# A change to a kernel

A Trainium2 kernel in Tile for eight cores. Each change is traced through the code before it is run; then its result is given, and at the end why.

## The inputs

From the reference program:

~~~python
kernel_name = 'mk_adj_preln_d1_adj_r2_a017d9'
_drawn_inputs = setup_float32
def setup_float32(seed: int=0):
    np.random.seed(seed)
    _w = jnp.asarray
    def _rec_inputs():
        import jax
        import jax.numpy as jnp
        _gk = jax.random.key(0)
        x = -0.0002928 + 1 * jax.random.normal(jax.random.fold_in(_gk, 1), (8192, 256), jnp.float32)
        _w = (1.0 + jnp.arange(8192, dtype=jnp.float32)) ** (-0.5)
        _w = _w / _w.mean()
        _pij = jnp.clip(0.000244141 * _w[:, None] * _w[None, :], 0.0, 1.0)
        _a = jax.random.uniform(jax.random.fold_in(_gk, 2), (8192, 8192)) < _pij
        _a = jnp.logical_or(_a, jnp.eye(8192, dtype=bool))
        _af = _a.astype(jnp.float32)
        _af = _af * jax.random.uniform(jax.random.fold_in(_gk, 3), (8192, 8192), jnp.float32, 0.05, 1)
        adj = _af
        return (x, adj)
    x, adj = _rec_inputs()
    def _L0_gnn_setup():
        import jax, jax.numpy as jnp
        import numpy as np
        EPS = 1e-08
        key = jax.random.key(0)
        k1, k2, k3, k4 = jax.random.split(key, 4)
        N, IN, OUT = (4096, 256, 256)
        x = jax.random.normal(k1, (N, IN), dtype=jnp.float32)
        adj = jax.random.uniform(k2, (N, N), dtype=jnp.float32)
        W = jax.random.normal(k3, (OUT, IN), dtype=jnp.float32) * (1.0 / np.sqrt(IN))
        b = jax.random.normal(k4, (OUT,), dtype=jnp.float32) * 0.01
        return {'x': x, 'adj': adj, 'W': W, 'b': b}
    _L0_gnn_all = _L0_gnn_setup()
    _L0_gnn_in = {k: v for k, v in _L0_gnn_all.items() if k in ('W', 'b')}
    del _L0_gnn_all
    return {'x': x, 'adj': adj, 'L0_gnn_W': _L0_gnn_in['W'], 'L0_gnn_b': _L0_gnn_in['b']}
def setup_float32(seed=0):
    import zlib
    import numpy as np
    out = dict(_drawn_inputs(seed))
    spreads = {}
    factors = {'L0_gnn_b': 7.393}
    for name, (base, spread) in spreads.items():
        noise = np.random.default_rng([zlib.crc32(name.encode()), seed]).standard_normal(out[name].shape)
        drawn = base * np.exp(spread * noise) if base else spread * noise
        out[name] = jnp.asarray(drawn.astype(out[name].dtype))
    for name, factor in factors.items():
        out[name] = (out[name] * factor).astype(out[name].dtype)
    return out
def setup_inputs():
    return {k: jnp.asarray(v).astype(jnp.bfloat16) for k, v in setup_float32(0).items()}
~~~

## The kernel

This version passes the check below.

~~~python
from concourse import mybir
import concourse.bass as bass
from concourse.masks import make_identity
from concourse.libnrt import ArmIdentity, PhysicalAddress
from concourse.replica_groups import get_dma_mask_from_physical
BF = mybir.dt.bfloat16
F32 = mybir.dt.float32
AF = mybir.ActivationFunctionType
ALU = mybir.AluOpType
ENG = mybir.EngineType
D = 256
NK = 8
NU = 16
GROUP = [list(range(8))]
ARMS = 128
PROMPT = (5, 6, 7, 8, 9)
NPE = 5
STEPS = [(u, None) for u in range(5)] + [(5, 0), (5, 1), (6, None), (7, 0), (7, 1), (8, 0), (9, 0), (8, 1), (9, 1),
                                         (10, None), (11, 0), (11, 1), (12, None), (13, 0), (13, 1), (14, None),
                                         (15, 0), (15, 1)]
FINAL = {u: s for s, (u, A) in enumerate(STEPS)}
PLACE = [(0, 0), (1, 0), (2, 0), (0, 0), (1, 0), (2, 0), (2, 1), (0, 0), (1, 0), (1, 1), (2, 0), (0, 0), (2, 1), (0, 1),
         (1, 0), (2, 0), (2, 1), (0, 0), (1, 0), (1, 1), (2, 0), (0, 0), (0, 1)]
DEFER = {4: 0, 6: 0}
SLOT = [0, 1, 2, 3, 4, 5, 6, 7, 8, 9, 10, 10, 11, 11, 11, 11]
PREP = {0: 0.9, 1: 0.6, 2: 0.3, 3: 0.6, 4: 0.3, 5: 0.6}
def input_shard_spec():
    rows = (("core_a", "core_b", "hbm"), None)
    return {"adj": rows, "x": rows}
def plan():
    load = [5.6, 9.2, 13.4, 17.3, 21.2, 23.5, 25.0, 28.9, 31.0, 32.7, 35.0, 36.9, 39.2, 41.5, 45.3, 47.5, 49.3, 53.0,
            54.9, 57.0, 60.8, 63.1, 64.7]
    t_z = [load[FINAL[u]] + (5.6 if u < NPE else 5.0 if u in PROMPT else 8.0) for u in range(NU)]
    t_z = [max(t_z[v] for v in range(NU) if SLOT[v] == SLOT[u]) for u in range(NU)]
    t_tr = {}
    for s, (u, A) in enumerate(STEPS):
        for half in range(2) if A is None else [A]:
            t_tr[u // 2, half] = load[s] + (2.8 if u < 2 else 1.7 if A == 0 else 2.3 if u < NPE else 3.5 if A is None else 3.5)
    events = [(load[FINAL[u]] + 0.95, 1.2, ("sum", u)) for u in range(NPE)]
    events += [(load[FINAL[u]] + 2.2, c, ("prep", u)) for u, c in PREP.items()]
    events.sort()
    todo = {m: list(range(NU)) for m in range(NK)}
    begun = set()
    items = [[] for _ in STEPS]
    t, s, c = 5.5, 0, 0.526
    while any(todo.values()):
        while s + 1 < len(STEPS) and load[s + 1] - 1.0 <= t and not any(e[2][1] <= STEPS[s][0] and FINAL[e[2][1]] <= s for e in events):
            s += 1
        if events and events[0][0] <= t + 0.5 * c:
            t0, cost, item = events.pop(0)
            items[s].append(item)
            t = max(t, t0) + cost
            continue
        best = None
        for m in range(NK):
            if not todo[m] or (m % 2 and m - 1 not in begun):
                continue
            u = todo[m][0]
            if t_tr[m, u // 8] > t or t_z[u] > t:
                continue
            left = len(todo[m]) if t < t_z[NU - 1] else 1000 - (m // 2 + 4 * (m % 2))
            if best is None or left > best[0]:
                best = (left, m, u)
        if best is None:
            if 0 < s <= FINAL[11]:
                items[s].append(None)
            t += 0.16
            continue
        _, m, u = best
        todo[m].pop(0)
        begun.add(m)
        items[s].append((m, u))
        t += c
    return items
def kernel(tc, ins, outs):
    nc = tc.nc
    adj, x, W, bvec = ins["adj"], ins["x"], ins["L0_gnn_W"], ins["L0_gnn_b"]
    out = outs[0]
    items = plan()
    pid = nc.sync.partition_id()
    phys = {ArmIdentity(k, n=ARMS).logical: k for k in range(ARMS)}
    with tc.sbuf_pool(name="res", bufs=1) as res, \
         tc.sbuf_pool(name="junkp", bufs=1) as junkp, \
         tc.sbuf_pool(name="work", bufs=2) as work, \
         tc.psum_pool(name="accp", bufs=1) as accp, \
         tc.psum_pool(name="psp", bufs=1) as psp, \
         tc.manual_schedule(engines={ENG.PE, ENG.DVE, ENG.Activation, ENG.SP, ENG.Pool}):
        prep_pool = tc.sbuf_pool(name="prep", bufs=1)
        prep = prep_pool.__enter__()
        adjT = [res.tile([128, 32, 128], F32, name=f"adjT{k}") for k in range(NK)]
        adjB = [t[:].bitcast(BF).rearrange("p b (i t) -> p b i t", t=2) for t in adjT]
        zr = [res.tile([128, 2, 2, D], BF, name=f"zr{u}") for u in range(NU)]
        natb = [res.tile([128, 2, 2048], BF, name=f"nat{i}") for i in range(3)]
        acc = [accp.tile([128, 2, D], F32, name=f"acc{m}") for m in range(4)]
        xh = [res.tile([128, 2, D], BF, name=f"x{h}") for h in range(4)]
        xs = [xh[k // 2][:, k % 2] for k in range(NK)]
        z0s = [res.tile([128, D], BF, name=f"z0_{k}") for k in range(NK)]
        dis = res.tile([128, NK], F32, name="dis")
        adj_q = adj[:, :].rearrange("i (a c) -> a i c", a=4)
        def load_step(s):
            (u, A), (j, half) = STEPS[s], PLACE[s]
            for I in range(2):
                rows = slice(64 * u + 32 * I, 64 * u + 32 * I + 32)
                if A is None:
                    for a in range(4):
                        nc.sync.dma_start(out=natb[j][32 * a:32 * a + 32, I], in_=adj[rows, 2048 * a:2048 * a + 2048])
                else:
                    for h in range(2):
                        c0, c1 = 1024 * h + 512 * A, 1024 * half + 512 * h
                        nc.sync.dma_start(out=natb[j][:, I, c1:c1 + 512], in_=adj_q[:, rows, c0:c0 + 512])
        x_v = x[:, :].rearrange("(h k p) d -> h p k d", p=128, k=2)
        w_nat = prep.tile([128, 2, D], BF, name="w_nat")
        b_bc = res.tile([128, D], BF, name="b_bc")
        nc.sync.dma_start(out=xh[0][:], in_=x_v[0])
        nc.scalar.dma_start(out=w_nat[:], in_=W[:, :].rearrange("(o p) d -> p o d", p=128))
        nc.scalar.dma_start(out=xh[1][:], in_=x_v[1])
        load_step(0)
        nc.sync.dma_start(out=xh[2][:], in_=x_v[2])
        load_step(1)
        nc.sync.dma_start(out=xh[3][:], in_=x_v[3])
        load_step(2)
        eps5 = res.tile([128, 1], F32, name="eps5")
        nc.vector.memset(eps5[:], 1e-5)
        eps8 = res.tile([128, 1], F32, name="eps8")
        nc.vector.memset(eps8[:], 1e-8)
        warm = res.tile([128, 1], F32, name="warm")
        nc.scalar.activation(warm[:], eps5[:], AF.Sqrt)
        ident = prep.tile([128, 128], BF, name="ident")
        make_identity(nc, ident[:])
        m32 = res.tile([128, 32], BF, name="m32")
        with nc.allow_low_precision(reason="zeros and ones"):
            nc.vector.tensor_reduce(m32[:], ident[:].rearrange("p (b i) -> p i b", b=4),
                                    axis=mybir.AxisListType.X, op=ALU.add)
        wT = prep.tile([128, 2, D], BF, name="wT")
        wps = psp.tile([128, 2, D], BF, name="tp")
        for ii in range(2):
            for o in range(2):
                nc.tensor.transpose(wps[:, ii, 128 * o:128 * o + 128], w_nat[:, o, 128 * ii:128 * ii + 128], ident[:])
        nc.scalar.copy(wT[:], wps[:])
        rstd = [res.tile([128, 2], F32, name=f"rstd{p}") for p in range(4)]
        mv = res.tile([128, 2, 2], F32, name="mv")
        st = res.tile([128, 2, 6], F32, name="st")
        nm = [res.tile([128, 2], F32, name=f"nm{p}") for p in range(4)]
        sv = [res.tile([128, 2], F32, name=f"sv{p}") for p in range(4)]
        ys, tps, yTs, zps = {}, {}, {}, {}
        def junk_act(n, rows=slice(0, 128)):
            return junkp.tile([128, 2048], mybir.dt.uint8, name="ja")[rows, 0:n]
        def prep_n(p, j):
            nc.scalar.activation(junk_act(D), xh[p][:, j], AF.Copy, scale=-1.0 / D, accum_out=nm[p][:, j:j + 1])
        def prep_v(p, j):
            nc.scalar.activation(junk_act(D), xh[p][:, j], AF.Square, bias=nm[p][:, j:j + 1],
                                 accum_out=sv[p][:, j:j + 1])
        def prep_q(p):
            nc.scalar.activation(rstd[p][:], sv[p][:], AF.Sqrt, bias=eps5[:], scale=1.0 / D)
        def prep_r(p):
            nc.vector.reciprocal(rstd[p][:], rstd[p][:])
        def prep_y(p, j):
            k = 2 * p + j
            ys[k] = prep.tile([128, D], BF, name="y", bufs=4)
            if p:
                nc.scalar.activation(ys[k][:], xs[k], AF.Relu, bias=nm[p][:, j:j + 1])
            else:
                nc.vector.tensor_scalar(ys[k][:], xs[k], mv[:, j, 0:1], 0.0, op0=ALU.subtract, op1=ALU.max)
        def prep_t(p):
            tp = tps[p] = psp.tile([128, 2, 2, 128], BF, name="tp")
            for j in range(2):
                for ii in range(2):
                    nc.tensor.transpose(tp[:, j, ii], ys[2 * p + j][:, 128 * ii:128 * ii + 128], ident[:])
        def prep_c(p):
            yTs[p] = prep.tile([128, 2, 2, 128], BF, name="yT")
            nc.scalar.copy(yTs[p][:], tps[p][:])
        def prep_m(p):
            zps[p] = psp.tile([128, 2, D], F32, name=f"zp{p % 2}")
            for j in range(2):
                for ii in range(2):
                    nc.tensor.matmul(zps[p][:, j], lhsT=yTs[p][:, j, ii], rhs=wT[:, ii], start=ii == 0, stop=ii == 1)
        def prep_z(k):
            nc.scalar.activation(z0s[k][:], zps[k // 2][:, k % 2], AF.Copy, scale=rstd[k // 2][:, k % 2:k % 2 + 1])
        for j in range(2):
            nc.vector.bn_stats(st[:, j], xs[j])
        for j in range(2):
            nc.vector.bn_aggr(mv[:, j], st[:, j])
        for j in range(2):
            prep_y(0, j)
        nc.scalar.activation(rstd[0][:], mv[:, :, 1], AF.Sqrt, bias=eps5[:], scale=1.0)
        prep_r(0)
        prep_t(0)
        prep_c(0)
        for j in range(2):
            prep_n(1, j)
            prep_v(1, j)
        for j in range(2):
            prep_y(1, j)
        dve_fill = {1: [(prep_r, 1)], 3: [(prep_r, 2)], 4: [(prep_r, 3)]}
        pe_fill = {0: [(prep_m, 0), (prep_t, 1)], 1: [(prep_m, 1)], 2: [(prep_t, 2)], 3: [(prep_m, 2)], 4: [(prep_t, 3)],
                   5: [(prep_m, 3)]}
        stats = {p: [(f, p, j) for f in (prep_n, prep_v) for j in range(2)] for p in range(2, 4)}
        relus = {p: [(prep_y, p, j) for j in range(2)] for p in range(2, 4)}
        act_fill = {0: [(prep_z, 1), (prep_q, 1), (prep_c, 1)], 1: stats[2] + relus[2] + [(prep_q, 2)],
                    2: [(prep_z, 2), (prep_z, 3), (prep_c, 2)] + stats[3],
                    3: relus[3] + [(prep_q, 3), (prep_z, 4), (prep_z, 5)], 4: [(prep_c, 3)], 9: [(prep_z, 6)],
                    11: [(prep_z, 7)]}
        parts = [res.tile([128, 2, 2], F32, name=f"parts{i}") for i in range(6)]
        for ps in parts:
            nc.gpsimd.memset(ps[:], 0.0)
        def run(table, u):
            for f, *args in table.get(u, []):
                f(*args)
        idle = acc[3][:, 0]
        started = [False] * NK
        def unit_product(m, u):
            bank = acc[m // 2]
            for b in range(2):
                for t in range(2):
                    st_ = (m % 2 == 0) and not started[m]
                    started[m] = True
                    nc.tensor.matmul(bank[:, m % 2], lhsT=adjB[m][:, 2 * u + b, :, t], rhs=zr[u][:, b, t],
                                     start=st_, stop=u == NU - 1 and b == 1 and t == 1, skip_group_check=True)
        gats = {}
        split = {u for u, A in STEPS if A is not None}
        def parts_of(u):
            return parts[u % 4] if u in split else parts[4 + u % 2]
        sqs = {}
        rs = psp.tile([128, D], F32, name="rs")
        deg5 = res.tile([128, 1], F32, name="deg5")
        def sum_rows(u):
            for c in range(0, 2048, D):
                for I in range(2):
                    r0 = 64 * (u % 2) + 32 * I
                    nc.tensor.matmul(rs[r0:r0 + 32], lhsT=m32[:], rhs=natb[PLACE[FINAL[u]][0]][:, I, c:c + D],
                                     start=c == 0, stop=c == 2048 - D, skip_group_check=True)
        def gather(u):
            ps = parts_of(u)
            gat = gats[u] = work.tile([32, 4, 4], F32, name="gat")
            eng = nc.vector if u in PROMPT else nc.gpsimd
            for q in range(4):
                eng.tensor_copy(gat[:, q], ps[32 * q:32 * q + 32].rearrange("p i j -> p (i j)"))
        def root(u):
            if u < NPE:
                rows = slice(64 * (u % 2), 64 * (u % 2) + 64)
                nc.scalar.activation(junk_act(D, rows), rs[rows], AF.Copy, accum_out=deg5[rows])
                sq = sqs[u] = work.tile([128, 1], F32, name="sq")
                nc.scalar.activation(sq[rows], deg5[rows], AF.Sqrt, bias=eps8[rows], scale=1.0)
            else:
                deg = work.tile([32, 2], F32, name="deg")
                nc.vector.tensor_reduce(deg[:], gats[u][:].rearrange("p q (i j) -> p i q j", i=2),
                                        axis=mybir.AxisListType.XY, op=ALU.add)
                sq = sqs[u] = work.tile([32, 2], F32, name="sq2")
                nc.scalar.activation(sq[:], deg[:], AF.Sqrt, bias=eps8[0:32], scale=1.0)
        def invert(u):
            k, b0 = u // 2, 64 * (u % 2)
            if u < NPE:
                nc.vector.reciprocal(dis[b0:b0 + 64, k:k + 1], sqs[u][b0:b0 + 64])
            else:
                for I in range(2):
                    nc.vector.reciprocal(dis[b0 + 32 * I:b0 + 32 * I + 32, k:k + 1], sqs[u][:, I:I + 1])
        with tc.collective(replica_groups=GROUP, shared_outs=[z[:] for z in zr], sems=SLOT[-1] + 2) as cc:
            sems = cc.sems
            def send(u):
                k, b0 = u // 2, 64 * (u % 2)
                z = z0s[k]
                nc.vector.tensor_scalar(z[b0:b0 + 64], z0s[k][b0:b0 + 64], dis[b0:b0 + 64, k:k + 1], None,
                                        op0=ALU.mult)
                for t in range(2):
                    n = cc.remote_dma_broadcast_einops(
                        zr[u][:, :, t], z[b0 + t:b0 + 64:2], remote_sem=sems[SLOT[u]], local_sem=sems[-1],
                        repeat="R (b q) f -> S (R q) b f", sizes=dict(q=16))
                if u == NU - 1 or SLOT[u] != SLOT[u + 1]:
                    mine = [v for v in range(NU) if SLOT[v] == SLOT[u]]
                    cc.wait_inc(sems[SLOT[u]], 2 * len(mine) * n, acquire=[zr[v][:] for v in mine])
            def freed_by(s):
                whole = STEPS[s][1] is None
                return max((FINAL[STEPS[r][0]] if STEPS[r][0] < NPE else r for r in range(s) if PLACE[r][0] == PLACE[s][0] and
                            (whole or STEPS[r][1] is None or PLACE[r] == PLACE[s])), default=-1)
            pending, loaded = None, 3
            for _ in range(10):
                nc.tensor.matmul(idle, lhsT=ident[:], rhs=xs[0], start=True, stop=True, skip_group_check=True)
            for s, (u, A) in enumerate(STEPS):
                k, h = u // 2, u % 2
                j, half = PLACE[s]
                nat, ps = natb[j], parts_of(u)
                def act_sum(I, i, c0, c1):
                    nc.scalar.activation(junk_act(c1 - c0), nat[:, I, c0:c1], AF.Copy, accum_out=ps[:, I, i:i + 1])
                def dve_sum(I, i, c0, c1):
                    jd = junkp.tile([128, 1024], BF, name="jd")
                    nc.vector.tensor_scalar(jd[:, 0:c1 - c0], nat[:, I, c0:c1], 1.0, None, op0=ALU.mult, op1=ALU.add,
                                            accum_out=ps[:, I, i:i + 1])
                def transpose(I):
                    n, c0, b0 = (32, 0, 0) if A is None else (16, 1024 * half, 16 * A)
                    src = nat[:, I, c0:c0 + 64 * n].bitcast(F32).rearrange("p (h b q) -> p b h q", h=2, q=16)
                    nc.vector.transpose(adjT[k][:, b0:b0 + n, 64 * h + 32 * I:64 * h + 32 * I + 32], src)
                final = s == FINAL[u]
                prompt = final and u in PROMPT
                c0 = 1024 * half
                if u < NPE:
                    for I in range(2):
                        transpose(I)
                        if not I:
                            run(dve_fill, u)
                elif A is None:
                    act_sum(0, 0, 0, 2048)
                    transpose(0)
                    if pending is not None:
                        root(pending)
                    act_sum(1, 0, 0, 1024)
                    dve_sum(1, 1, 1024, 2048)
                    if pending is not None:
                        invert(pending)
                        send(pending)
                    transpose(1)
                else:
                    act_sum(0, A, c0, c0 + 1024)
                    transpose(0)
                    if pending in DEFER:
                        invert(pending)
                        send(pending)
                    (dve_sum if A or u == 9 else act_sum)(1, A, c0, c0 + 1024)
                    if not prompt:
                        transpose(1)
                    if pending is not None and pending not in DEFER:
                        root(pending)
                        invert(pending)
                        send(pending)
                pending = None
                for item in items[s]:
                    if item is None:
                        nc.tensor.matmul(idle, lhsT=ident[:], rhs=wT[:, 0], start=True, stop=True, skip_group_check=True)
                    elif item[0] == "sum":
                        v = item[1]
                        sum_rows(v)
                        root(v)
                        if v == 0:
                            run(pe_fill, 0)
                            prep_z(0)
                        if v not in DEFER:
                            invert(v)
                            send(v)
                    elif item[0] == "prep":
                        if item[1]:
                            run(pe_fill, item[1])
                    elif s < len(STEPS) - 1:
                        unit_product(*item)
                if final:
                    run(act_fill, u)
                if u == 10 and final:
                    prep_pool.__exit__(None, None, None)
                    recv_pool = tc.sbuf_pool(name="recvp", bufs=1)
                    recvp = recv_pool.__enter__()
                    extra = [recvp.tile([128, 7, D], BF, name=f"extra{i}") for i in range(2)]
                if final and u >= NPE:
                    gather(u)
                if prompt:
                    root(u)
                    if A is not None:
                        transpose(1)
                    if u not in DEFER:
                        invert(u)
                        send(u)
                if final and (u in DEFER or u >= NPE and not prompt):
                    pending = u
                while loaded < len(STEPS) and freed_by(loaded) <= s:
                    load_step(loaded)
                    loaded += 1
                if s == len(STEPS) - 3:
                    nc.sync.dma_start(out=b_bc[:], in_=bvec[:].unsqueeze(0).to_broadcast([128, D]))
            root(NU - 1)
            invert(NU - 1)
            send(NU - 1)
            cc.wait_inc(sems[-1], 2 * NU * nc.gpsimd.remote_dma_broadcast_local_sem_inc, block_collective=True)
        for m in range(NK):
            nc.vector.tensor_tensor(out=xs[m], in0=xs[m], in1=b_bc[:], op=ALU.add)
        recv = [natb[m // 2][:, m % 2, 0:7 * D].rearrange("p (r f) -> p r f", r=7) for m in range(6)] \
            + [e[:] for e in extra]
        with tc.collective(replica_groups=GROUP, shared_outs=[n[:] for n in natb] + [e[:] for e in extra],
                           sems=NK + 1) as cc:
            sems = cc.sems
            done = [0] * NK
            for lst in items[:-1]:
                for item in lst:
                    if item and isinstance(item[0], int):
                        done[item[0]] += 1
            order = []
            for m, v in items[-1]:
                unit_product(m, v)
                done[m] += 1
                if done[m] == NU:
                    order.append(m)
                    nc.vector.scalar_tensor_tensor(out=xs[m], in0=acc[m // 2][:, m % 2], scalar=dis[:, m:m + 1],
                                                   in1=xs[m], op0=ALU.mult, op1=ALU.add)
            for arm in tc.SwitchCoreId([ENG.Pool], n=ARMS):
                rank = arm.logical % 8
                dst = phys[arm.logical - rank]
                pa_ = ArmIdentity(dst, n=ARMS).pa
                if rank:
                    for m in order:
                        mask = get_dma_mask_from_physical(int(arm), dst)
                        cc.remote_dma(recv[m][:, rank - 1], xs[m], remote_sem=sems[m], local_sem=sems[NK],
                                      pid=pa_.pnc, routing_id=pa_.rid, dma_engine_mask=mask)
                    cc.wait_inc(sems[NK], NK * bin(mask).count("1"), block_collective=True)
                else:
                    n = 0
                    for r in range(1, 8):
                        n += bin(get_dma_mask_from_physical(phys[arm.logical + r], int(arm))).count("1")
                    cc.wait_entry_barrier(synchronizes=[recv[order[0]]])
                    for m in order:
                        cc.wait_inc(sems[m], n, acquire=[recv[m]])
            out_v = out[:, :].rearrange("(r m p) d -> m p r d", r=8, m=NK)
            with tc.If(pid == 0):
                for m in order:
                    nc.sync.dma_start(out=out_v[m, :, 0], in_=xs[m])
                    nc.sync.dma_start(out=out_v[m, :, 1:8], in_=recv[m])
        recv_pool.__exit__(None, None, None)
~~~

## The check

Each version is built for the chip and then run in the instruction-level simulator with its race detector on. The run must end, and the outputs must be finite and agree with the reference within bounds. A version can fail by a data race, a semaphore race, a deadlock, NaN or inf, wrong values, a read of memory that it has not written, or a refusal by the build. The simulator fills memory that was never written with NaN and refuses most reads of bytes that still belong to an earlier tile. Tile gives a tile its slot at its first write; tiles of one tag take their slots in the order in which the code first writes them, while other ready work may be reordered; a deadlock over slots is found when the kernel is built.

## Change 1, to the kernel above

~~~diff
--- before.py
+++ after.py
@@ -13,8 +13,8 @@
 NU = 16
 GROUP = [list(range(8))]
 ARMS = 128
-PROMPT = (5, 6, 7, 8, 9)
-NPE = 5
+PROMPT = (7, 8, 9)
+NPE = 7
 STEPS = [(u, None) for u in range(5)] + [(5, 0), (5, 1), (6, None), (7, 0), (7, 1), (8, 0), (9, 0), (8, 1), (9, 1),
                                          (10, None), (11, 0), (11, 1), (12, None), (13, 0), (13, 1), (14, None),
                                          (15, 0), (15, 1)]
@@ -297,6 +297,9 @@
                         transpose(I)
                         if not I:
                             run(dve_fill, u)
+                            if pending is not None:
+                                invert(pending)
+                                send(pending)
                 elif A is None:
                     act_sum(0, 0, 0, 2048)
                     transpose(0)
~~~

### Trace

1. Hunk by hunk.
- Constants: `PROMPT` loses 5 and 6, and `NPE` goes from 5 to 7. This touches `plan()` (`t_z`, `t_tr`, sum events), `freed_by`, `gather`, `root`, `invert`, PSUM tile `rs`, `deg5`, tags `sq`/`sq2`/`gat`, and `parts`.
- Loop: the `u < NPE` branch gains `invert(pending)` and `send(pending)` after `transpose(0)`. It touches `dis`, `z0s`, `zr` and `sems[SLOT[u]]`.

2. Is a split unit legal for `sum_rows`? Unit 5 is steps 5 and 6, with places (2,0) and (2,1). Step 5 fills columns 0:1024 of `natb[2]`, step 6 fills 1024:2048, and partitions are 32a+i in both load forms. `sum_rows(5)` reads `natb[PLACE[FINAL[5]][0]]` = `natb[2]`, columns 0:2048, so it covers 4×2048 = 8192 columns per row. `m32` folds partitions mod 32. Rows go to `rs[64:96]` and `rs[96:128]`; `start` at c=0 opens each quadrant. Unit 6 reads `natb[0]` whole and writes `rs[0:64]`. The values are right.

3. Are the sums emitted at the right step? Sum 5 has time 25.0+0.95 = 25.95. Step 6 opens at t≥24.0 once prep 4 (23.4) is popped, and s stays at 6 while sum 5 or prep 5 (27.2) remains. So sum 5 is in `items[6]`. Sum 6 is at 29.85; s=7 opens at 27.9 and holds until it pops, so it is in `items[7]`.

4. Is the buffer overwritten before the sum? Load 10 goes to (2,0): `freed_by(10)` takes r=5, now `FINAL[5]` = 6 instead of 5. The `load_step` loop runs after the items of step 6, hence after `sum_rows(5)`. Load 11 to (0,0) is freed by r=7 at 7, after `sum_rows(6)`. Load 12 to (2,1) comes behind 11. Every overwrite is traced after its reader, so Tile orders it.

5. Pending sends. Step 4: sum 4 runs `root(4)`, and 4 is in `DEFER`, so `pending = u` gives 4. Step 5 now takes the first branch; without the second hunk, `pending = None` would drop unit 4. With it, after `transpose(0)`, `invert(4)` reads `sqs[4][0:64]`, already written, and `send(4)` follows once, under `if not I`. Step 6: pending None; sum 5 does root, invert, send. Step 7: sum 6 does root only; pending becomes 6. Step 8, `(7, 0)`, takes the else branch: `if pending in DEFER:` inverts and sends 6, and the later `pending not in DEFER` skips it. Units 0 to 4 and 7 to 15 keep their paths, so each unit is sent once, in the old order, and the count `2 * NU` still holds.

6. Are products traced after their sends? `t_z[4]` = 26.8 falls in step 6, after send 4 in step 5. `t_z[5]` = 30.6 falls in step 8, after send 5 in step 6. `t_z[6]` = 34.5 falls in step 10, after send 6 in step 8. PE reaches sum 5 before any unit-4 product, and no PE product stands before its own sum. No wait cycle appears.

7. Transposes: `t_tr[2,1]` drops to 27.3, but step 6 traces that transpose before its items. `transpose` uses `half` and `A`, so the first branch handles splits: blocks 0:16 and 16:32.

8. Tags: `sq` has two slots. `sq` of 5 takes 3's slot, already inverted; `sq` of 6 takes 4's, read by `invert(4)` in step 5. `gat` and `sq2` simply start at unit 7. `deg5` and `rs` are reused on one half after their readers; Tile serializes PE and ACT on the bank, as the Trainium skill's PSUM page demands of same bank × quadrant pairs.

9. Could the new plan put an idle matmul (reading `wT`) in steps 15 or 16, after `prep_pool` closes at step 14? Step 15 opens at 46.5 and step 17 at 52.0. Unit 8 products (five, from 44.2) end no earlier than 46.83. Unit 9's five (from 46.5) end no earlier than 49.46. Then m=5, ready at 49.2, supplies eight to at least 53.67. No gap, so no `None` there.

10. Idle writes to `acc[3]` end by step 16, before m=6, whose transposes begin at step 17. `items[-1]` still holds only products, since all events pop by step 7, and units 12 to 15 finish after 72.7, so `order` gets all eight.

11. Operands: `eps8[rows]`, `dis[b0:b0+64]` and `sqs[u][b0:b0+64]` share start partitions 0 or 64. `z0s[2]` and `z0s[3]` are written in `act_fill` 2, before sends 5 and 6.

12. Nothing found fails. The riskiest new access is `sum_rows(5)` over both halves of `natb[2]` against load 10; `FINAL[STEPS[r][0]] if STEPS[r][0] < NPE else r` closes it. The forecast is a pass.

Verdict before the run: it passes the check (chance of passing: 88 in 100).

### Result

The version passed the check.

## Why change 1 passed

A near version failed with a data race:

~~~text
concourse.bass_interp.WorkerRaceCondition: Worker process crashed during simulation: 1 (exit code 1), 2 (exit code 1), 3 (exit code 1), 4 (exit code 1), 5 (exit code 1), 6 (exit code 1), 7 (exit code 1), 8 (exit code 1)
Worker 1 raised bass_rust.RaceCondition: Single-core race (core 0)
WRITE(z0_2_153) without proper synchronization with prior op READ(z0_2_153) that updates collective_12_88 to 176, but this WRITE only waited on collective_12_88 >= 0. The prior op reads the source of core 0's remote-DMA group 11: 1 of 8 directions arrived; core 0 semaphore 106: arrival value 2, this WRITE is ordered after 0 (semaphore values counted in increments since the start of the program).
[cut]
~~~

From that version to this one:

~~~diff
--- before.py
+++ after.py
@@ -14,5 +14,5 @@
 GROUP = [list(range(8))]
 ARMS = 128
-PROMPT = (5, 6, 7, 8, 9)
+PROMPT = (7, 8, 9)
 NPE = 7
 STEPS = [(u, None) for u in range(5)] + [(5, 0), (5, 1), (6, None), (7, 0), (7, 1), (8, 0), (9, 0), (8, 1), (9, 1),
~~~

The change most easily breaks at the one send per unit. A unit below `NPE` is sent from the "sum" item (`sum_rows(v)`, `root(v)`, then `invert(v)`, `send(v)` unless deferred). A unit in `PROMPT` is also sent under `if prompt:`, again unless deferred, since `prompt = final and u in PROMPT`. Outside `DEFER` the two sets must therefore be disjoint, a rule that comes from the code. `PROMPT = (7, 8, 9)` beside `NPE = 7` keeps it. The passing kernel had 5 to 9 beside `NPE = 5`.

The near version kept 5 and 6 in `PROMPT`. In step 6, sum 5 sends unit 5, and the `if prompt:` block then runs `send(5)` again. Its `tensor_scalar` rewrites `z0s[2][64:128]` while the first broadcast is still reading those bytes. The message names z0_2 and group 11. After two groups each for units 0 to 4, unit 5's pair holds that group whether the count starts at 0 or 1, so unit 5 is the likely sender.

Only `cc.wait_inc(sems[-1], ...)` counts the local completions. With `block_collective=True` it runs as a Pool wait that holds this collective's later sends, signals and waits. It stands after all sends and has no `acquire=` that would make a later write of `z0s` wait, so the second write "only waited on collective_12_88 >= 0". Unit 6 is in `DEFER` and would be sent once even there; only its `root` would repeat. On one send per unit, the halves of each `z0s` tile are each rewritten once.

On a chip. No chip run of this version is shown, and a pass in the simulator leaves that open.

The trace in hindsight. The forecast was right. Step 5 decided it: unit 5 is sent by sum 5 in step 6, and "each unit is sent once". It did not say that dropping 5 from `PROMPT` is what prevents a second send, and step 12 named another access, `natb[2]`, as the riskiest, so the protecting edit was only partly credited. One statement in step 5 is false: "Units 0 to 4 and 7 to 15 keep their paths". Unit 4 moved: it was sent by `if pending in DEFER` in the else branch of step 5, and is now sent by the added lines in the `u < NPE` branch. Its place in the send order is the same. The schedule times in steps 3, 6, 7 and 9 recount correctly. The pass settles the simulator's view of the `natb`, `sq` and `rs` reuse.

To carry over. When a threshold moves units from one send path to another, check that every membership list which triggers a send is changed with it, so that each unit's in-place scaling and broadcast happen exactly once. A repeated send rewrites a source that its first remote DMA may still be reading.
